# A change to a kernel

A Trainium2 kernel in Tile for eight cores. Each change is traced through the code before it is run; then its result is given, and at the end why.

## The inputs

From the reference program:

~~~python
kernel_name = 'mk_sandwich_d1_jaxref_r4_e3824c'
~~~

The reference program's inputs, by name, type and shape, before any split over the cores:

~~~text
L0_attn_x: bfloat16 [8, 1024, 512]
L0_attn_w_project: bfloat16 [1536, 512]
L0_attn_w_out: bfloat16 [512, 512]
L0_ffn_gate_w: bfloat16 [512, 64]
L0_ffn_bias: bfloat16 [64]
L0_ffn_w_gate: bfloat16 [64, 512, 192]
L0_ffn_w_up: bfloat16 [64, 512, 192]
L0_ffn_w_down: bfloat16 [64, 192, 512]
L0_ffn_ws_gate: bfloat16 [512, 192]
L0_ffn_ws_up: bfloat16 [512, 192]
L0_ffn_ws_down: bfloat16 [192, 512]
~~~

## The kernel

This version passes the check below. Parts that the changes do not touch are left out, as marked.

~~~python
import itertools
import ml_dtypes
import numpy as np
import concourse.bass as bass
from concourse import mybir
from concourse.kernels.custom_comms.mesh import (
    tile_mesh_allgather_device,
    tile_mesh_alltoall_device,
)
F32 = mybir.dt.float32
F16 = mybir.dt.float16
BF = mybir.dt.bfloat16
I32 = mybir.dt.int32
ALU = mybir.AluOpType
AF = mybir.ActivationFunctionType
AX = mybir.AxisListType
GROUPS = [list(range(8))]
CAP = 96
TAKE = (6, 6, 6, 3, 3, 2)
EPS = 1e-5
def input_shard_spec():
    cores = ("core_a", "core_b", "hbm")
    return {
        "L0_attn_x": (None, cores, None),
        "L0_ffn_w_gate": (cores, None, None),
        "L0_ffn_w_up": (cores, None, None),
        "L0_ffn_w_down": (cores, None, None),
    }
def _tables():
    i = np.arange(128)
    big = np.zeros((128, 4, 128), np.float32)
    big[:, 0] = np.eye(128)
    big[:, 1] = (i[:, None] <= i[None, :]).astype(np.float32)
    big[:, 2] = (i[:, None] < i[None, :]).astype(np.float32)
    big[:, 3, 0] = i
    big[:, 3, 64:128] = np.arange(64)[None, :] * CAP + 1
    pid = np.zeros((8, 16), np.float32)
    pid[:, 0:8] = np.eye(8)
    pid[:, 8:16] = (np.arange(8)[:, None] * 8 + np.arange(8)[None, :]) * 64
    iot = np.zeros((128, 144), np.float32)
    iot[:, 0:CAP] = np.arange(CAP)[None, :]
    iot[:, 96] = i * 128.0
    return big.reshape(128, 512), pid, np.eye(64, dtype=np.float16), iot.astype(np.float16)
def kernel(tc, ins, outs):
    nc = tc.nc
    out = outs[0]
    x_in = ins["L0_attn_x"]
    w_project = ins["L0_attn_w_project"]
    w_out = ins["L0_attn_w_out"]
    t_big, t_pid, t_eye, t_iot = _tables()
    d_big = nc.inline_tensor(t_big, name="tab_big")
    d_b16 = nc.inline_tensor(t_big[:, 0:384].astype(np.float16), name="tab_b16")
    d_bbf = nc.inline_tensor(t_big[:, 0:128].astype(ml_dtypes.bfloat16), name="tab_bbf")
    d_iot = nc.inline_tensor(t_iot, name="tab_iot")
    d_pid = nc.inline_tensor(t_pid, name="tab_pid")
    d_eye = nc.inline_tensor(t_eye, name="tab_eye")
    X2 = nc.dram_tensor("x2_rows", [8, 8, 128, 512], F16)
    CUM = nc.dram_tensor("cum_rows", [64, 64, 128], F16)
    YE = nc.dram_tensor("ye_rows", [8, 8, CAP, 512], BF)
    pid = nc.sync.partition_id()
    from contextlib import ExitStack
    with ExitStack() as es:
        pool = lambda **kw: es.enter_context(tc.tile_pool(**kw))
        cst = pool(name="cst", bufs=1)
        big = pool(name="big", bufs=3)
        ew = pool(name="ew", bufs=1)
        wk = pool(name="wk", bufs=2)
        sm = pool(name="sm", bufs=2)
        ptp = pool(name="ptp", bufs=3)
        gp = pool(name="gp", bufs=4)
        ps_s = pool(name="ps_s", bufs=2, space=bass.MemoryType.PSUM)
        ps_a = pool(name="ps_a", bufs=1, space=bass.MemoryType.PSUM)
        ps_m = pool(name="ps_m", bufs=2, space=bass.MemoryType.PSUM)
        def misc(shape, dt, name):
            return ps_m.tile(shape, dt, name=name, tag="misc")
        x_sb = cst.tile([128, 8, 512], BF, name="x_sb")
        for p in range(4):
            nc.sync.dma_start(
                out=x_sb[:, 2 * p : 2 * p + 2, :],
                in_=x_in[2 * p : 2 * p + 2].rearrange("b t h -> t b h"),
            )
        t16 = cst.tile([128, 3, 128], F16, name="t16")
        nc.scalar.dma_start(out=t16[:], in_=d_b16[:, :].rearrange("p (a b) -> p a b", a=3))
        tbf = cst.tile([128, 128], BF, name="tbf")
        nc.scalar.dma_start(out=tbf[:], in_=d_bbf[:, :])
        wq_nat = cst.tile([64, 3, 512], BF, name="wq_nat", tag="wq_oh")
        nc.scalar.dma_start(
            out=wq_nat[:],
            in_=w_project[:, :].rearrange("(t r) h -> r t h", t=3)[bass.ds(nc.scalar.partition_id() * 64, 64)],
        )
        wo_nat = cst.tile([128, 4, 512], BF, name="wo_nat", tag="wohsh")
        nc.scalar.dma_start(out=wo_nat[:], in_=w_out[:, :].rearrange("(a p) d -> p a d", p=128))
        t32 = cst.tile([128, 128], F32, name="t32")
        iot = cst.tile([128, 144], F16, name="iot")
        id16, tri_inc, tri_str = t16[:, 0, :], t16[:, 1, :], t16[:, 2, :]
        tri_lt = tri_str
        idbf = tbf[:, :]
        iota_p, e96 = t32[:, 0:1], t32[:, 64:128]
        pidt = cst.tile([128, 16], F32, name="pidt")
        esel = cst.tile([64, 8], F16, name="esel")
        bias_t = cst.tile([128, 64], BF, name="bias_t")
        gw = cst.tile([128, 4, 64], BF, name="gw")
        wsg = cst.tile([128, 4, 2, 192], BF, name="wsg")
        wsd = cst.tile([96, 2, 512], BF, name="wsd")
        def late_loads():
            nc.sync.dma_start(out=gw[:], in_=ins["L0_ffn_gate_w"][:, :].rearrange("(c p) e -> p c e", p=128))
            nc.sync.dma_start(out=bias_t[:], in_=ins["L0_ffn_bias"][:].partition_broadcast(128))
            nc.sync.dma_start(out=wsg[:, :, 0, :], in_=ins["L0_ffn_ws_gate"][:, :].rearrange("(c p) f -> p c f", p=128))
            nc.sync.dma_start(out=wsg[:, :, 1, :], in_=ins["L0_ffn_ws_up"][:, :].rearrange("(c p) f -> p c f", p=128))
            nc.sync.dma_start(out=t32[:], in_=d_big[:, 384:512])
            nc.sync.dma_start(out=iot[:], in_=d_iot[:, :])
            nc.sync.dma_start(out=pidt[:], in_=d_pid[bass.ds(pid, 1), :].partition_broadcast(128).rearrange("p a b -> p (a b)"))
            nc.sync.dma_start(out=esel[:], in_=d_eye[:, bass.ds(pid * 8, 8)])
            nc.sync.dma_start(out=wsd[:], in_=ins["L0_ffn_ws_down"][:, :].rearrange("(a p) d -> p a d", p=96))
        ones16 = cst.tile([128, 32], F16, name="ones16")
        nc.vector.memset(ones16[:], 1.0)
        zeros64 = cst.tile([64, 16], F32, name="zeros64")
        nc.vector.memset(zeros64[:], 0.0)
        mhalf = cst.tile([128, 2], F32, name="mhalf")
        nc.gpsimd.memset(mhalf[:], -0.5)
        rcs = cst.tile([128, 8, 16], F32, name="rcs")
        XT = [big.tile([128, 8, 1024], F16, name=f"xt{p}", tag="big") for p in range(4)]
        def rstd_of(mv, n, name, pool_pow=False):
            r = sm.tile([128, n, 1], F32, name=name)
            if pool_pow:
                nc.vector.tensor_scalar_add(out=r[:], in0=mv[:, :, 1:2], scalar1=EPS)
                nc.gpsimd.tensor_tensor(out=r[:], in0=r[:], in1=mhalf[:, 0:n].unsqueeze(2), op=ALU.pow)
                return r
            v = sm.tile([128, n, 1], F32, name=name + "_v")
            t = sm.tile([128, n, 1], F32, name=name + "_t")
            nc.vector.tensor_scalar_add(out=v[:], in0=mv[:, :, 1:2], scalar1=EPS)
            ri = r[:].bitcast(I32)
            nc.vector.tensor_scalar(out=ri, in0=v[:].bitcast(I32), scalar1=1, scalar2=None, op0=ALU.logical_shift_right)
            nc.vector.tensor_scalar(out=ri, in0=ri, scalar1=-1.0, scalar2=float(0x5F1FFFF9), op0=ALU.mult, op1=ALU.add)
            for c2, c1_ in ((0.703952253, 0.703952253 * 2.38924456), (0.5, 1.5)):
                nc.vector.tensor_tensor(out=t[:], in0=r[:], in1=r[:], op=ALU.mult)
                nc.vector.scalar_tensor_tensor(out=t[:], in0=t[:], scalar=-c2, in1=v[:], op0=ALU.mult, op1=ALU.mult)
                nc.vector.scalar_tensor_tensor(out=r[:], in0=t[:], scalar=c1_, in1=r[:], op0=ALU.add, op1=ALU.mult)
            return r
        def stats(srcs, name, pool_pow=False):
            n = len(srcs)
            st = sm.tile([128, n, 6], F32, name=name + "_st")
            mv = sm.tile([128, n, 2], F32, name=name + "_mv")
            for b in range(n):
                nc.vector.bn_stats(out=st[:, b, :], in_=srcs[b])
                nc.vector.bn_aggr(out=mv[:, b, :], in_=st[:, b, :])
            return mv, rstd_of(mv, n, name + "_rs", pool_pow)
        def ln1_stats(lo, hi):
            st = sm.tile([128, hi - lo, 6], F32, name=f"l1s{lo}", bufs=1)
            mv = sm.tile([128, hi - lo, 2], F32, name=f"l1m{lo}", bufs=1)
            for b in range(lo, hi):
                nc.vector.bn_stats(out=st[:, b - lo, :], in_=x_sb[:, b, :])
                nc.vector.bn_aggr(out=mv[:, b - lo, :], in_=st[:, b - lo, :])
            return mv, rstd_of(mv, hi - lo, f"l1r{lo}")
        def ln1(p, mv, rs, o):
            xn = wk.tile([128, 2, 512], F16, name="xn", tag="h16", bufs=2)
            tp = misc([128, 2, 4, 128], F16, "xtp")
            mine = wk.tile([128, 2, 512], F16, name="mine", tag="fin", bufs=4)
            for b in range(2):
                nc.vector.tensor_scalar(
                    out=xn[:, b, :], in0=x_sb[:, 2 * p + b, :], scalar1=mv[:, o + b, 0:1], scalar2=rs[:, o + b, :],
                    op0=ALU.subtract, op1=ALU.mult,
                )
                for c in range(4):
                    nc.tensor.transpose(tp[:, b, c, :], xn[:, b, c * 128 : (c + 1) * 128], id16)
            nc.scalar.copy(mine[:, 0], tp[:, 0].rearrange("p c t -> p (c t)"))
            nc.vector.tensor_copy(mine[:, 1], tp[:, 1].rearrange("p c t -> p (c t)"))
            tile_mesh_allgather_device(
                tc, XT[p][:], mine[:].rearrange("p b f -> p (b f)"), "R p f -> S p R f", replica_groups=GROUPS, stream="x"
            )
        wT = cst.tile([128, 4, 3, 64], BF, name="wT")
        woT = cst.tile([128, 8, 512], BF, name="woT")
        def prep_weights():
            tp = misc([128, 4, 3, 64], BF, "wtp")
            for c in range(4):
                for t in range(3):
                    nc.tensor.transpose(tp[:, c, t, :], wq_nat[:, t, c * 128 : (c + 1) * 128], idbf[0:64, 0:64])
            nc.scalar.copy(wT[:], tp[:])
        def prep_wout():
            for r2 in range(4):
                tp = misc([128, 2, 4, 128], BF, "wotp")
                for i in range(2):
                    r = 2 * r2 + i
# ... lines 184 to 192 left out
        def qkv(p, res):
            xv = XT[p][:].rearrange("p r (b c t) -> p r b c t", b=2, c=4)
            qk = [wk.tile([128, 1024], F16, name=f"qk{t}") for t in range(2)]
            v = wk.tile([128, 2, 8, 64], F16, name="v")
            res.extend(qk + [v])
            def proj(t, half):
                ps = misc([128, 512], F32, "qkps")
                for c in range(4):
                    for b in range(2):
                        nc.tensor.matmul(
                            ps[64 * b : 64 * b + 64, :], lhsT=wT[:, c, t, :],
                            rhs=xv[:, 4 * half : 4 * half + 4, b, c, :],
                            start=(c == 0), stop=(c == 3),
                        )
                nc.scalar.copy(qk[t][:, half * 512 : (half + 1) * 512], ps[:])
            proj(0, 0)
            yield
            proj(1, 0)
            yield
            for half in range(2):
                ps = misc([128, 2, 4, 64], F32, "vps")
                for b in range(2):
                    for r in range(4):
                        for c in range(4):
                            nc.tensor.matmul(
                                ps[:, b, r, :], lhsT=xv[:, 4 * half + r, b, c, :], rhs=wT[:, c, 2, :],
                                start=(c == 0), stop=(c == 3),
                            )
                nc.vector.tensor_copy(v[:, :, 4 * half : 4 * half + 4], ps[:])
                yield
            proj(0, 1)
            yield
            proj(1, 1)
            yield
        def attention(p, res, oXs):
            qT, kT, v = res
            oT = wk.tile([128, 1024], F16, name="oT", bufs=1)
            steps = [(qc, j) for qc in range(2) for j in range(4 * qc + 4)]
            acc = {}
            def scores(qc, j):
                q0 = max(128 * j, 512 * qc)
                w = 512 * (qc + 1) - q0
                pt = ptp.tile([128, 4, 512], F16, name="pt")
                for pr in range(2):
                    s_ps = ps_s.tile([128, 2, 512], F32, name="s_ps")
# ... lines 238 to 247 left out
                    if 128 * j >= 512 * qc:
# ... lines 249 to 251 left out
                        )
                return pt, q0 - 512 * qc, w
            def values(qc, j, pt, c0, w):
                last = 4 * qc + 3
                if j == 0:
                    acc["o"] = ps_a.tile([128, 512], F32, name="o_ps")
                    acc["l"] = ps_a.tile([128, 512], F32, name="l_ps")
# ... lines 259 to 272 left out
                if j == last:
                    lt = wk.tile([128, 16, 32], F32, name="lt", tag="f32")
# ... lines 275 to 277 left out
                    rb = wk.tile([128, 16, 32], F32, name="rb", tag="f32")
                    nc.vector.tensor_copy(rb[:], rc.to_broadcast([128, 16, 32]))
                    rl = wk.tile([128, 512], F32, name="rl", tag="f32")
# ... lines 281 to 285 left out
            for qc, j in steps:
                cur = scores(qc, j)
                if prev is not None:
                    values(*prev)
                prev = (qc, j) + cur
                yield
            values(*prev)
            oX = wk.tile([128, 8, 128], F16, name="oX", bufs=1)
            tile_mesh_alltoall_device(
                tc, oX[:], oT[:].rearrange("p (s t) -> p s t", s=8), replica_groups=GROUPS, stream="o"
            )
            oXs.append(oX)
        def attention_safe(p, res, oXs):
            qT, kT, v = res
            oT = wk.tile([128, 1024], F16, name="oT", bufs=1)
            scale = float(1.0 / np.sqrt(32.0))
            for qc in range(2):
                o_ps = ps_a.tile([128, 512], F32, name="o_ps")
                l_ps = ps_a.tile([128, 512], F32, name="l_ps")
                for bh in range(4):
                    hs = slice(32 * bh, 32 * bh + 32)
                    for qt in range(4):
                        q0 = 512 * qc + 128 * qt
                        n = q0 // 128 + 1
                        s_ps = ps_s.tile([128, 2, 512], F32, name="s_ps")
                        sv = s_ps[:].rearrange("p a b -> p (a b)")
                        for c in range((n + 3) // 4):
                            w = min(512, 128 * n - 512 * c)
                            nc.tensor.matmul(
                                s_ps[:, c, 0:w], lhsT=qT[hs, q0 : q0 + 128], rhs=kT[hs, 512 * c : 512 * c + w],
                                start=True, stop=True,
                            )
                        nc.vector.scalar_tensor_tensor(
                            out=sv[:, q0 : q0 + 128], in0=tri_lt, scalar=-1e30, in1=sv[:, q0 : q0 + 128],
                            op0=ALU.mult, op1=ALU.add,
                        )
                        nm = sm.tile([128, 1], F32, name="nm")
                        nc.vector.tensor_reduce(out=nm[:], in_=sv[:, 0 : 128 * n], axis=AX.X, op=ALU.max)
                        nc.vector.tensor_scalar(out=nm[:], in0=nm[:], scalar1=-scale, scalar2=None, op0=ALU.mult)
                        pn = ptp.tile([128, 4, 512], F16, name="pn", tag="pt")
                        pnv = pn[:].rearrange("p a b -> p (a b)")
                        nc.scalar.activation(
                            out=pnv[:, 0 : 128 * n], in_=sv[:, 0 : 128 * n], func=AF.Exp, scale=scale, bias=nm[:]
                        )
                        tp = misc([128, 8, 128], F16, "pnt")
                        for j in range(n):
                            nc.tensor.transpose(tp[:, j, :], pnv[:, 128 * j : 128 * j + 128], id16)
                        nc.vector.tensor_copy(pnv[:, 1024 : 1024 + 128 * n], tp[:, 0:n].rearrange("p a b -> p (a b)"))
                        for j in range(n):
                            pj = pnv[:, 1024 + 128 * j : 1152 + 128 * j]
                            nc.tensor.matmul(
                                l_ps[hs, 128 * qt : 128 * qt + 128], lhsT=ones16[:], rhs=pj,
                                start=(j == 0), stop=(j == n - 1), tile_position=(0, 32 * bh), skip_group_check=True,
                            )
                        for j in range(n):
                            pj = pnv[:, 1024 + 128 * j : 1152 + 128 * j]
                            nc.tensor.matmul(
                                o_ps[hs, 128 * qt : 128 * qt + 128],
                                lhsT=v[:, bh // 2, j, 32 * (bh % 2) : 32 * (bh % 2) + 32], rhs=pj,
                                start=(j == 0), stop=(j == n - 1), tile_position=(0, 32 * bh), skip_group_check=True,
                            )
                rl = wk.tile([128, 512], F32, name="rl", tag="f32")
                nc.vector.reciprocal(rl[:], l_ps[:])
                nc.vector.tensor_tensor(out=oT[:, 512 * qc : 512 * qc + 512], in0=o_ps[:], in1=rl[:], op=ALU.mult)
                yield
            oX = wk.tile([128, 8, 128], F16, name="oX", bufs=1)
            tile_mesh_alltoall_device(
                tc, oX[:], oT[:].rearrange("p (s t) -> p s t", s=8), replica_groups=GROUPS, stream="o"
            )
            oXs.append(oX)
        t_sb = cst.tile([128, 8, 512], F32, name="t_sb")
        c1 = cst.tile([128, 8], F32, name="c1")
        inc = cst.tile([64, 64], F32, name="inc")
        exc = cst.tile([64, 64], F32, name="exc")
        slot_i = cst.tile([128, 8, 6], I32, name="slot_i")
        w_k = cst.tile([128, 8, 6], F32, name="w_k")
        kf = cst.tile([128, 8, 8], F32, name="kf")
        def post(p, oXs, xo, routed):
            oX = oXs[0]
            aps = [misc([128, 512], F32, "a_ps") for _ in range(2)]
            for r in range(8):
                for b in range(2):
                    nc.tensor.matmul(
                        aps[b][:], lhsT=oX[64 * b : 64 * b + 64, r, :], rhs=woT[64 * b : 64 * b + 64, r, :],
                        start=(r == 0), stop=(r == 7),
                    )
            mv, rs = stats([a[:] for a in aps], "l2", p < 2)
            nc.vector.tensor_tensor(
                out=c1[:, 2 * p : 2 * p + 2].unsqueeze(2), in0=mv[:, :, 0:1], in1=rs[:], op=ALU.mult
            )
            for b in range(2):
                nc.vector.scalar_tensor_tensor(
                    out=t_sb[:, 2 * p + b, :], in0=aps[b][:], scalar=rs[:, b, :], in1=x_sb[:, 2 * p + b, :],
                    op0=ALU.mult, op1=ALU.add,
                )
            yield from norm2(p, xo, routed)
        def norm2(p, xo, routed):
            mv2, rs2 = stats([t_sb[:, 2 * p + b, :] for b in range(2)], "l3", p < 2)
            xn2 = wk.tile([128, 2, 512], F16, name="xn2", tag="h16", bufs=2)
            for b in range(2):
                nc.vector.tensor_scalar(
                    out=xn2[:, b, :], in0=t_sb[:, 2 * p + b, :], scalar1=mv2[:, b, 0:1], scalar2=rs2[:, b, :],
                    op0=ALU.subtract, op1=ALU.mult,
                )
            if routed:
                tile_mesh_allgather_device(
                    tc, X2[2 * p : 2 * p + 2], xn2[:], "R p b f -> S b R p f", replica_groups=GROUPS, stream="x2"
                )
            yield -4
            tp = misc([128, 4, 2, 128], F16, "x2tp")
            for b in range(2):
                for c in range(4):
                    nc.tensor.transpose(tp[:, c, b, :], xn2[:, b, c * 128 : (c + 1) * 128], id16)
            xn2T = wk.tile([128, 4, 2, 128], F16, name="xn2T", bufs=1)
            nc.vector.tensor_copy(xn2T[:], tp[:])
            xo.append(xn2T)
            yield -1
        def router(p, xo, ro):
# ... lines 404 to 408 left out
            sc = sm.tile([128, 2, 64], F32, name="sc", bufs=3)
            nc.scalar.activation(out=sc[:], in_=lg[:], func=AF.Tanh, scale=0.5)
            nc.vector.tensor_scalar(out=sc[:], in0=sc[:], scalar1=0.5, scalar2=0.5, op0=ALU.mult, op1=ALU.add)
            sb = sm.tile([128, 2, 64], F32, name="sb")
            nc.vector.tensor_tensor(out=sb[:], in0=sc[:], in1=bias_t[:].unsqueeze(1).to_broadcast([128, 2, 64]), op=ALU.add)
            g4 = sb[:].rearrange("p b (g i) -> p (b g) i", i=8)
            hi1 = sm.tile([128, 16, 4], F32, name="hi1")
            lo1 = sm.tile([128, 16, 4], F32, name="lo1")
            V = nc.vector.tensor_tensor
# ... lines 418 to 421 left out
            while n > 1:
                n //= 2
                h2 = sm.tile([128, 16, n], F32, name=f"hi_{n}")
                l2 = sm.tile([128, 16, n], F32, name=f"lo_{n}")
                m2 = sm.tile([128, 16, n], F32, name=f"mi_{n}")
# ... lines 427 to 431 left out
            gs = sm.tile([128, 2, 8], F32, name="gs")
            V(out=gs[:].rearrange("p b g -> p (b g)").unsqueeze(2), in0=hi[:], in1=lo[:], op=ALU.add)
            cmp = sm.tile([128, 2, 8, 8], F32, name="cmp")
            V(
                out=cmp[:], in0=gs[:].unsqueeze(2).to_broadcast([128, 2, 8, 8]),
                in1=gs[:].unsqueeze(3).to_broadcast([128, 2, 8, 8]), op=ALU.is_gt,
            )
            pen = sm.tile([128, 2, 8], F32, name="pen")
            nc.vector.tensor_reduce(out=pen[:].unsqueeze(3), in_=cmp[:], axis=AX.X, op=ALU.add)
            nc.vector.tensor_scalar(out=pen[:], in0=pen[:], scalar1=3.5, scalar2=-1e30, op0=ALU.is_gt, op1=ALU.mult)
            tmp = sm.tile([128, 2, 64], F32, name="tmp")
# ... lines 443 to 446 left out
            top = sm.tile([128, 2, 8], F32, name="top")
            for b in range(2):
                nc.vector.max(out=top[:, b, :], in_=tmp[:, b, :])
            sel = sm.tile([128, 2, 64], F16, name="sel", bufs=3)
# ... lines 451 to 455 left out
            cum = sm.tile([64, 2, 128], F16, name="cum")
            nc.vector.tensor_copy(cum[:], cps[:])
            cumX = sm.tile([64, 8, 256], F16, name="cumX", bufs=1)
            tile_mesh_allgather_device(
                tc, cumX[:], cum[:].rearrange("p b t -> p (b t)"), "R p f -> S p R f", replica_groups=GROUPS, stream="c"
            )
            ro.append((sc, sel, tmp, top, cumX))
            yield -3
        def totals(p, ro):
            cumX = ro[0][4]
            V = nc.vector.tensor_tensor
            cv = cumX[:].rearrange("p r (b t) -> p b r t", b=2)
            for b in range(2):
                nc.sync.dma_start(out=CUM[:, 16 * p + 8 * b : 16 * p + 8 * b + 8, :], in_=cv[:, b])
            tot = sm.tile([64, 16], F32, name="tot")
            nc.vector.tensor_copy(tot[:].rearrange("p (b r) -> p b r", b=2), cv[:, :, :, 127])
            sl = slice(16 * p, 16 * p + 16)
            nc.vector.tensor_tensor_scan(
                out=inc[:, sl], data0=tot[:], data1=zeros64[:],
                initial=(0.0 if p == 0 else inc[:, 16 * p - 1 : 16 * p]), op0=ALU.add, op1=ALU.add,
            )
            V(out=exc[:, sl], in0=inc[:, sl], in1=tot[:], op=ALU.subtract)
            yield
        def slots(p, ro):
            sc, sel, tmp, top, _ = ro[0]
            V = nc.vector.tensor_tensor
            sl = slice(16 * p, 16 * p + 16)
            wv = sm.tile([128, 2, 64], F32, name="wv")
            V(out=wv[:], in0=sc[:], in1=sel[:], op=ALU.mult)
            ws = sm.tile([128, 2, 1], F32, name="ws")
            nc.vector.tensor_reduce(out=ws[:], in_=wv[:], axis=AX.X, op=ALU.add)
            nc.vector.reciprocal(ws[:], ws[:])
            for b in range(2):
                nc.vector.tensor_scalar(out=wv[:, b], in0=wv[:, b], scalar1=ws[:, b], scalar2=2.5, op0=ALU.mult, op1=ALU.mult)
            yield
            ob = sm.tile([64, 2, 8], F32, name="ob")
            V(
                out=ob[:], in0=exc[:, sl].rearrange("p (b r) -> p b r", b=2),
                in1=pidt[0:64, 0:8].unsqueeze(1).to_broadcast([64, 2, 8]), op=ALU.mult,
            )
            obr = sm.tile([64, 2, 1], F32, name="obr")
            nc.vector.tensor_reduce(out=obr[:], in_=ob[:], axis=AX.X, op=ALU.add)
            ob16 = sm.tile([64, 2], F16, name="ob16")
            nc.vector.tensor_scalar_min(out=ob16[:].unsqueeze(2), in0=obr[:], scalar1=1024.0)
            obb = sm.tile([64, 2, 128], F16, name="obb")
            nc.vector.tensor_copy(obb[:], ob16[:].unsqueeze(2).to_broadcast([64, 2, 128]))
            pps = misc([128, 2, 64], F32, "pps")
            for b in range(2):
                nc.tensor.matmul(pps[:, b, :], lhsT=tri_str, rhs=sel[:, b, :], start=True, stop=False)
                nc.tensor.matmul(pps[:, b, :], lhsT=obb[:, b, :], rhs=id16[0:64, 0:64], start=False, stop=True)
            vld = sm.tile([128, 2, 64], F32, name="vld")
            nc.vector.tensor_scalar(out=vld[:], in0=pps[:], scalar1=float(CAP) - 0.5, scalar2=None, op0=ALU.is_lt)
            V(out=wv[:], in0=wv[:], in1=vld[:], op=ALU.mult)
            key = sm.tile([128, 2, 64], F32, name="key")
            V(out=key[:], in0=pps[:], in1=e96.unsqueeze(1).to_broadcast([128, 2, 64]), op=ALU.add)
            V(out=vld[:], in0=vld[:], in1=sel[:], op=ALU.mult)
            V(out=key[:], in0=key[:], in1=vld[:], op=ALU.mult)
            for b in range(2):
                nc.vector.max(out=kf[:, 2 * p + b, :], in_=key[:, b, :])
            kp = kf[:, 2 * p : 2 * p + 2, 0:6]
            nc.vector.tensor_scalar(
                out=slot_i[:, 2 * p : 2 * p + 2, :], in0=kp, scalar1=1.0, scalar2=0.0, op0=ALU.subtract, op1=ALU.max
            )
            yield
            eq = sm.tile([128, 2, 6, 64], F32, name="eq", bufs=1)
            V(
                out=eq[:], in0=key[:].unsqueeze(2).to_broadcast([128, 2, 6, 64]),
                in1=kp.unsqueeze(3).to_broadcast([128, 2, 6, 64]), op=ALU.is_equal,
            )
            yield
            V(out=eq[:], in0=eq[:], in1=wv[:].unsqueeze(2).to_broadcast([128, 2, 6, 64]), op=ALU.mult)
            nc.vector.tensor_reduce(out=w_k[:, 2 * p : 2 * p + 2, :].unsqueeze(3), in_=eq[:], axis=AX.X, op=ALU.add)
            yield
        def glu(dst, g_ap, u_ap, shape, tag):
            th = wk.tile(shape, F32, name="th" + tag, bufs=1)
            nc.scalar.activation(out=th[:], in_=g_ap, func=AF.Tanh, scale=0.5)
            h1 = th
            nc.vector.scalar_tensor_tensor(out=h1[:], in0=th[:], scalar=1.0, in1=g_ap, op0=ALU.add, op1=ALU.mult)
            nc.vector.scalar_tensor_tensor(out=dst, in0=h1[:], scalar=0.5, in1=u_ap, op0=ALU.mult, op1=ALU.mult)
        def shared_h(p, xo):
            xn2T = xo[0]
            for ft in range(2):
                ps = misc([96, 2, 256], F32, "shp")
                for gu in range(2):
                    for c in range(4):
                        nc.tensor.matmul(
                            ps[:, gu, :], lhsT=wsg[:, c, gu, 96 * ft : 96 * ft + 96],
                            rhs=xn2T[:, c].rearrange("p b t -> p (b t)"), start=(c == 0), stop=(c == 3),
                        )
                glu(hsh[:, p, ft].rearrange("p b t -> p (b t)"), ps[:, 0], ps[:, 1], [96, 256], "s")
                yield
        xgT = cst.tile([128, 8, 4, CAP], F16, name="xgT")
        def dispatch(nt):
            S = CAP
            cumt = cst.tile([64, 8, 128], F16, name="cumt")
            nc.sync.dma_start(out=cumt[0:nt], in_=CUM[bass.ds(pid * 8, 8), 0:nt, :].rearrange("e i t -> i e t"))
            i16 = sm.tile([64, 2, nt], F16, name="i16")
            nc.vector.tensor_scalar_min(out=i16[:, 0, :], in0=exc[:, 0:nt], scalar1=1024.0)
            nc.vector.tensor_scalar_min(out=i16[:, 1, :], in0=inc[:, 0:nt], scalar1=1024.0)
            bps = misc([nt, 2, 8], F32, "bps")
            for a in range(2):
                nc.tensor.matmul(bps[:, a, :], lhsT=i16[:, a, :], rhs=esel[:], start=True, stop=True)
            ei = sm.tile([nt, 2, 8], F16, name="ei")
            nc.vector.tensor_copy(ei[:], bps[:])
            te = sm.tile([nt, 8, 2], F16, name="te")
            nc.vector.tensor_copy(te[:, :, 0], iot[0:nt, 96:97].to_broadcast([nt, 8]))
            nc.vector.tensor_copy(te[:, :, 1], bps[:, 0, :])
            oh = cst.tile([64, 8, S], F16, name="oh", tag="wq_oh")
            oh2 = cst.tile([64, 8, S], F16, name="oh2")
            io = iot[0:nt, 0:S].unsqueeze(1).to_broadcast([nt, 8, S])
            nc.vector.tensor_tensor(
                out=oh[0:nt], in0=io, in1=ei[:, 0, :].unsqueeze(2).to_broadcast([nt, 8, S]), op=ALU.is_ge
            )
            nc.vector.tensor_tensor(
                out=oh2[0:nt], in0=io, in1=ei[:, 1, :].unsqueeze(2).to_broadcast([nt, 8, S]), op=ALU.is_ge
            )
            nc.vector.tensor_tensor(out=oh[0:nt], in0=oh[0:nt], in1=oh2[0:nt], op=ALU.subtract)
            yield -2
            tps = misc([S, 8, 2], F32, "tps")
            for j in range(8):
                nc.tensor.matmul(tps[:, j, :], lhsT=oh[0:nt, j, :], rhs=te[:, j, :], start=True, stop=True)
            need = sm.tile([S, 8], F32, name="need")
            nc.vector.tensor_scalar(
                out=need[:].unsqueeze(2), in0=tps[:, :, 1:2], scalar1=-1.0, scalar2=iota_p[0:S], op0=ALU.mult, op1=ALU.add
            )
            tb = sm.tile([S, 8], F32, name="tb")
            nc.vector.tensor_copy(tb[:].unsqueeze(2), tps[:, :, 0:1])
            cnt = sm.tile([S, 8], F32, name="cnt")
            for h in range(2):
                cp = misc([S, 4, 128], F32, "cp")
                for i in range(4):
                    j = 4 * h + i
                    nc.tensor.matmul(cp[:, i, :], lhsT=oh[0:nt, j, :], rhs=cumt[0:nt, j, :], start=True, stop=True)
                for i in range(4):
                    j = 4 * h + i
                    jk = sm.tile([S, 128], F16, name="jk")
                    nc.vector.tensor_scalar(
                        out=jk[:], in0=cp[:, i, :], scalar1=need[:, j : j + 1], scalar2=0.0, op0=ALU.is_le, op1=ALU.add,
                        accum_out=cnt[:, j : j + 1],
                    )
            nc.vector.tensor_tensor(out=cnt[:], in0=cnt[:], in1=tb[:], op=ALU.add)
            tok = sm.tile([S, 8], I32, name="tok")
            nc.vector.tensor_scalar_min(out=tok[:], in0=cnt[:], scalar1=float(nt * 128 - 1))
            xg = cst.tile([S, 8, 512], F16, name="xg")
            xflat = X2[:, :, :, :].rearrange("b r t h -> (b r t) h")
            for j in range(8):
                nc.gpsimd.indirect_dma_start(
                    out=xg[:, j, :], out_offset=None, in_=xflat,
                    in_offset=bass.IndirectOffsetOnAxis(ap=tok[:, j : j + 1], axis=0),
                )
            xgs[:] = [xg]
            yield
        xgs = []
        wts = []
        def load_weights(part):
            if part == 0:
                wd = big.tile([96, 8, 2, 512], BF, name="wd", tag="big")
                wga = big.tile([128, 5, 2, 4, 192], BF, name="wga", tag="big")
                wgb = ew.tile([128, 3, 2, 4, 192], BF, name="wgb")
                wts.extend([wd, wga, wgb])
            wd, wga, wgb = wts
            for j in range(8):
                wgu = wga[:, j] if j < 5 else wgb[:, j - 5]
                nc.sync.dma_start(out=wgu[:, 0], in_=ins["L0_ffn_w_gate"][j].rearrange("(c p) f -> p c f", p=128))
                nc.sync.dma_start(out=wgu[:, 1], in_=ins["L0_ffn_w_up"][j].rearrange("(c p) f -> p c f", p=128))
                nc.sync.dma_start(out=wd[:, j], in_=ins["L0_ffn_w_down"][j].rearrange("(a p) d -> p a d", p=96))
        def experts():
            ye = cst.tile([CAP, 8, 512], BF, name="ye")
            xg = xgs[0]
            wd, wga, wgb = wts
            hs = {}
            def turn(j2):
                tp = ps_s.tile([128, 2, 4, 128], F16, name="xgtp", tag="s_ps")
                for i in range(2):
                    for c in range(4):
                        nc.tensor.transpose(
                            tp[:, i, c, 0:CAP], xg[:, 2 * j2 + i, c * 128 : (c + 1) * 128], id16[0:CAP, 0:CAP]
                        )
                if j2 % 2:
                    nc.vector.tensor_copy(xgT[:, 2 * j2 : 2 * j2 + 2], tp[:, :, :, 0:CAP])
                else:
                    nc.scalar.copy(xgT[:, 2 * j2 : 2 * j2 + 2], tp[:, :, :, 0:CAP])
            def up(j):
                wgu = wga[:, j] if j < 5 else wgb[:, j - 5]
                ps = misc([96, 2, 2, CAP], F32, "eps")
                for gu in range(2):
                    for ft in range(2):
                        for c in range(4):
                            nc.tensor.matmul(
                                ps[:, gu, ft, :], lhsT=wgu[:, gu, c, 96 * ft : 96 * ft + 96], rhs=xgT[:, j, c, :],
                                start=(c == 0), stop=(c == 3),
                            )
                hs[j] = wk.tile([96, 2, CAP], BF, name="he")
                glu(hs[j][:], ps[:, 0], ps[:, 1], [96, 2, CAP], "e")
            def down(j):
                dp = ps_a.tile([CAP, 512], F32, name="dps", tag=("o_ps", "l_ps")[j % 2])
                for ft in range(2):
                    nc.tensor.matmul(dp[:], lhsT=hs[j][:, ft, :], rhs=wd[:, j, ft, :], start=(ft == 0), stop=(ft == 1))
                nc.scalar.copy(ye[:, j, :], dp[:])
                lo = {1: 0, 3: 2, 5: 4, 6: 6, 7: 7}.get(j)
                if lo is not None:
                    tile_mesh_allgather_device(
                        tc, YE[:, lo : j + 1, :, :], ye[:, lo : j + 1, :], "R p j f -> S R j p f",
                        replica_groups=GROUPS, stream="y",
                    )
            turn(0)
            up(0)
            yield
            for j in range(8):
                if j % 2 == 0 and j < 6:
                    turn(j // 2 + 1)
                if j < 7:
                    up(j + 1)
                    yield
                down(j)
                yield
        def gathers(ti, n):
            yflat = YE[:, :, :, :].rearrange("r j s h -> (r j s) h")
            g = big.tile([128, 2, 6, 512], BF, name="g", tag="big") if ti % 2 == 0 else gtiles[0]
            gtiles[:] = [g]
            for k in range(n):
                nc.gpsimd.indirect_dma_start(
                    out=g[:, ti % 2, k, :], out_offset=None, in_=yflat,
                    in_offset=bass.IndirectOffsetOnAxis(ap=slot_i[:, ti, k : k + 1], axis=0),
                )
            return g
        gtiles = []
        outs_n = [0]
        def final(ti, n, g=None):
            p, b = divmod(ti, 2)
            fin = wk.tile([128, 512], BF, name="fin", tag="fin", bufs=4)
            yp = misc([128, 512], F32, "yp")
            for ft in range(2):
                nc.tensor.matmul(
                    yp[:], lhsT=hsh[:, p, ft, b, :], rhs=wsd[:, ft, :], start=(ft == 0), stop=(ft == 1 and n == 0),
                )
            for k in range(n):
                dk = gp.tile([128, 128], F16, name="dk")
                nc.vector.tensor_scalar_mul(out=dk[:], in0=id16, scalar1=w_k[:, ti, k : k + 1])
                nc.tensor.matmul(yp[:], lhsT=dk[:], rhs=g[:, b, k, :], start=False, stop=(k == n - 1))
            mv, rs = stats([yp[:]], "l4")
            cc = sm.tile([128, 1], F32, name="cc")
            nc.vector.scalar_tensor_tensor(
                out=cc[:], in0=mv[:, 0, 0:1], scalar=rs[:, 0, :], in1=c1[:, ti : ti + 1], op0=ALU.mult, op1=ALU.add
            )
            u = wk.tile([128, 512], F32, name="u", tag="f32")
            nc.vector.scalar_tensor_tensor(
                out=u[:], in0=yp[:], scalar=rs[:, 0, :], in1=t_sb[:, ti, :], op0=ALU.mult, op1=ALU.add
            )
            nc.vector.tensor_scalar(out=fin[:], in0=u[:], scalar1=cc[:], scalar2=None, op0=ALU.subtract)
            yield
            outX = (
                cst.tile([128, 8, 512], BF, name="outXa", tag="xg") if outs_n[0] % 2 == 0
                else ew.tile([128, 8, 512], BF, name="outXb", tag="wgb")
            )
            outs_n[0] += 1
            tile_mesh_allgather_device(
                tc, outX[:], fin[:], "R p f -> S p R f", replica_groups=GROUPS, stream="f"
            )
            nc.sync.dma_start(out=out[ti].rearrange("(r t) h -> t r h", t=128), in_=outX[:])
            yield
        def guard(bad):
            mm = sm.tile([128, 2], F32, name="mm", bufs=1)
            rv = rcs[:].rearrange("p a b -> p (a b)")
            nc.vector.tensor_reduce(out=mm[:, 0:1], in_=rv, axis=AX.X, op=ALU.min)
            nc.vector.tensor_reduce(out=mm[:, 1:2], in_=rv, axis=AX.X, op=ALU.max)
            nc.vector.tensor_scalar(out=mm[:, 0:1], in0=mm[:, 0:1], scalar1=1.0 / 30000.0, scalar2=None, op0=ALU.is_ge)
            ok = sm.tile([128, 2], F16, name="ok", bufs=1)
            nc.vector.scalar_tensor_tensor(
                out=ok[:, 0:1], in0=mm[:, 1:2], scalar=1000.0, in1=mm[:, 0:1], op0=ALU.is_le, op1=ALU.mult
            )
            kk = sm.tile([128, 4], F32, name="kk", bufs=1)
            nc.vector.tensor_scalar(out=kk[:, 0:1], in0=kf[:, 3, 3:4], scalar1=0.5, scalar2=None, op0=ALU.is_le)
            for i, (b, k) in enumerate(((4, 3), (5, 2))):
                nc.vector.scalar_tensor_tensor(
                    out=kk[:, i + 1 : i + 2], in0=kf[:, b, k : k + 1], scalar=0.5, in1=kk[:, i : i + 1],
                    op0=ALU.is_le, op1=ALU.mult,
                )
            nc.vector.tensor_copy(ok[:, 1:2], kk[:, 2:3])
            nc.vector.scalar_tensor_tensor(
                out=ok[0:64, 1:2], in0=inc[:, 47:48], scalar=CAP - 0.5, in1=kk[0:64, 2:3], op0=ALU.is_ge, op1=ALU.mult
            )
            fp = misc([1, 2, 16], F32, "fps")
            nc.tensor.matmul(fp[:, 0, :], lhsT=ok[:, 0:1], rhs=ones16[:, 0:16], start=True, stop=True)
            nc.tensor.matmul(fp[:, 1, :], lhsT=ok[:, 1:2], rhs=ones16[:, 0:16], start=True, stop=True)
            fs = sm.tile([1, 2, 16], F32, name="fs", bufs=1)
            nc.vector.tensor_copy(fs[:], fp[:])
            fX = sm.tile([1, 8, 32], F32, name="fX", bufs=1)
            tile_mesh_allgather_device(
                tc, fX[:], fs[:].rearrange("p a b -> p (a b)"), "R p f -> S p R f", replica_groups=GROUPS, stream="g"
            )
            yield -4
            lo = sm.tile([1, 2], F32, name="lo", bufs=1)
            nc.vector.tensor_reduce(
                out=lo[:].unsqueeze(2), in_=fX[:].rearrange("p r (a b) -> p a r b", a=2)[:, :, :, 0], axis=AX.X, op=ALU.min
            )
            nc.vector.tensor_scalar(out=lo[:], in0=lo[:], scalar1=127.5, scalar2=None, op0=ALU.is_lt)
            nc.vector.scalar_tensor_tensor(
                out=bad[:], in0=lo[:, 0:1], scalar=2.0, in1=lo[:, 1:2], op0=ALU.mult, op1=ALU.add
            )
            yield
        def whole_again():
            m0 = ln1_stats(0, 2)
            m1 = ln1_stats(2, 8)
            xs = []
            for p in range(4):
                XT[p] = big.tile([128, 8, 1024], F16, name=f"xt{p}", tag="big")
                if p == 0:
                    ln1(0, *m0, 0)
                else:
                    ln1(p, *m1, 2 * p - 2)
                r_, o_, x_, q_ = [], [], [], []
                run(qkv(p, r_), attention_safe(p, r_, o_), post(p, o_, x_, True), router(p, x_, q_), totals(p, q_))
                run(slots(p, q_), shared_h(p, x_))
            experts_again()
        def experts_again():
            wts.clear()
            load_weights(0)
            run(dispatch(64), experts())
            for ti in range(8):
                run(final(ti, 6, gathers(ti, 6)))
        def route_rest():
            x_, q_ = [], []
            run(norm2(3, x_, True), router(3, x_, q_), totals(3, q_), slots(3, q_))
            experts_again()
        step = [0]
        lanes = []
        def pri(gen, off):
            while True:
                with tc.high_priority(off):
                    r = next(gen, "end")
                if r == "end":
                    return
                yield r
        def until(n):
            yield n
        def lane(rate, *gens):
            lanes.append([rate, 0.0, 0, itertools.chain(*gens)])
        def advance(lane_):
            r = next(lane_[3], "end")
            if r == "end":
                lanes.remove(lane_)
                return False
            if r is not None:
                lane_[2] = step[0] - r if r < 0 else r
            return True
        def weave(main):
            for _ in main:
                for la in list(lanes):
                    la[1] = min(la[1] + la[0], max(la[0], 1.0) + 1.0)
                    while la[1] >= 1.0 and la[2] <= step[0]:
                        la[1] -= 1.0
                        if not advance(la):
                            break
                step[0] += 1
        def drain():
            while lanes:
                for la in list(lanes):
                    advance(la)
        def run(*gens):
            for _ in itertools.chain(*gens):
                pass
        res = [[] for _ in range(4)]
        oXs = [[] for _ in range(4)]
        xo = [[] for _ in range(4)]
        ro = [[] for _ in range(4)]
        gs = {}
        bad = sm.tile([1, 1], I32, name="bad", bufs=1)
        def gather_all():
            for ti, n in enumerate(TAKE):
                gs[ti] = gathers(ti, n)
                yield
        def finals():
            for ti, n in enumerate(TAKE):
                yield from final(ti, n, gs[ti])
        engines = {mybir.EngineType.Pool, mybir.EngineType.SP, mybir.EngineType.PE}
        HP = 400
        with tc.manual_schedule(engines=engines):
            with tc.high_priority():
                prep_weights()
                m0 = ln1_stats(0, 2)
                ln1(0, *m0, 0)
                m1 = ln1_stats(2, 8)
                for p in range(1, 4):
                    ln1(p, *m1, 2 * p - 2)
            late_loads()
            run(qkv(0, res[0]))
            prep_wout()
            hsh = cst.tile([96, 4, 2, 2, 128], BF, name="hsh", tag="wohsh")
            lane(1, qkv(1, res[1]))
            weave(attention(0, res[0], oXs[0]))
            lane(2, until(12 + 2), pri(post(0, oXs[0], xo[0], True), HP), pri(router(0, xo[0], ro[0]), HP), shared_h(0, xo[0]), pri(totals(0, ro[0]), HP))
            lane(0.7, qkv(2, res[2]))
            weave(attention(1, res[1], oXs[1]))
            load_weights(0)
            lane(
                2, until(24 + 2), pri(post(1, oXs[1], xo[1], True), HP), pri(router(1, xo[1], ro[1]), HP),
                shared_h(1, xo[1]), pri(totals(1, ro[1]), HP),
            )
            lane(0.7, qkv(3, res[3]))
            weave(attention(2, res[2], oXs[2]))
            lane(
                2, until(36 + 2), pri(post(2, oXs[2], xo[2], True), HP), pri(router(2, xo[2], ro[2]), HP),
                shared_h(2, xo[2]), pri(totals(2, ro[2]), HP), pri(dispatch(48), HP),
            )
            weave(attention(3, res[3], oXs[3]))
            drain()
            lane(1, slots(0, ro[0]), slots(1, ro[1]), slots(2, ro[2]), guard(bad))
            lane(1, pri(experts(), HP), pri(gather_all(), HP))
            lane(1, post(3, oXs[3], xo[3], False), shared_h(3, xo[3]))
            drain()
            lane(1, final(6, 0), final(7, 0), finals())
            drain()
        rv = nc.values_load(bad[0:1, 0:1], min_val=0, max_val=3)
        with tc.If(rv >= 2):
            whole_again()
        with tc.If(rv == 1):
            route_rest()
~~~

## The check

Each version is built for the chip and then run in the instruction-level simulator with its race detector on. The run must end, and the outputs must be finite and agree with the reference within bounds. A version can fail by a data race, a semaphore race, a deadlock, NaN or inf, wrong values, a read of memory that it has not written, or a refusal by the build. The simulator fills memory that was never written with NaN and refuses most reads of bytes that still belong to an earlier tile. Tile gives a tile its slot at its first write; tiles of one tag take their slots in the order in which the code first writes them, while other ready work may be reordered; a deadlock over slots is found when the kernel is built. The race detector takes semaphore waits and drains, with what follows from them, as order. Queue order serves between TensorE's matmuls and transposes, except in the row-tile case below; on another engine it does not order a compute instruction's write after an earlier compute instruction's read, whatever the distance. It also counts as data races, when nothing orders them, two engines on one PSUM bank and 32-partition quadrant, reads included; two matmuls from different row tiles of one tiling mode into one bank and quadrant; and two Pool instructions in which different Q7 cores both read or both write the same 16 partitions, the cores being counted from each operand's start partition. A wait on an engine's compute instruction covers its earlier compute instructions. Most reads of SBUF or PSUM bytes last written under another tensor's name are refused, padding included.

## Change 1, to the kernel above

~~~diff
--- before.py
+++ after.py
@@ -3,6 +3,8 @@
 import numpy as np
 import concourse.bass as bass
 from concourse import mybir
+from concourse.libnrt import PhysicalAddress
+from concourse.replica_groups import get_dma_mask_from_physical, logical_to_physical_core_id
 from concourse.kernels.custom_comms.mesh import (
     tile_mesh_allgather_device,
     tile_mesh_alltoall_device,
@@ -16,7 +18,7 @@
 AX = mybir.AxisListType
 GROUPS = [list(range(8))]
 CAP = 96
-TAKE = (6, 6, 6, 3, 3, 2)
+TAKE = (6, 6, 6, 3, 3, 2, 0, 0)
 EPS = 1e-5
 def input_shard_spec():
     cores = ("core_a", "core_b", "hbm")
@@ -681,6 +683,7 @@
             return g
         gtiles = []
         outs_n = [0]
+        out_tags = ("xg", "wgb", "ye")
         def final(ti, n, g=None):
             p, b = divmod(ti, 2)
             fin = wk.tile([128, 512], BF, name="fin", tag="fin", bufs=4)
@@ -703,17 +706,33 @@
                 out=u[:], in0=yp[:], scalar=rs[:, 0, :], in1=t_sb[:, ti, :], op0=ALU.mult, op1=ALU.add
             )
             nc.vector.tensor_scalar(out=fin[:], in0=u[:], scalar1=cc[:], scalar2=None, op0=ALU.subtract)
-            yield
-            outX = (
-                cst.tile([128, 8, 512], BF, name="outXa", tag="xg") if outs_n[0] % 2 == 0
-                else ew.tile([128, 8, 512], BF, name="outXb", tag="wgb")
-            )
-            outs_n[0] += 1
-            tile_mesh_allgather_device(
-                tc, outX[:], fin[:], "R p f -> S p R f", replica_groups=GROUPS, stream="f"
-            )
-            nc.sync.dma_start(out=out[ti].rearrange("(r t) h -> t r h", t=128), in_=outX[:])
-            yield
+            return fin
+        def send(items):
+            bufs = []
+            for ti, fin in items:
+                tag = out_tags[outs_n[0] % len(out_tags)]
+                outs_n[0] += 1
+                pl = ew if tag == "wgb" else cst
+                bufs.append(pl.tile([128, 8, 512], BF, name=f"outX_{tag}", tag=tag))
+            with tc.collective(
+                replica_groups=GROUPS, shared_outs=[o[:] for o in bufs], sems=len(items), stream=f"f{items[0][0]}"
+            ) as cc:
+                for arm in tc.SwitchCoreId([mybir.EngineType.Pool, mybir.EngineType.SP]):
+                    rank = arm.logical % 8
+                    first = arm.logical - rank
+                    phys = [logical_to_physical_core_id(first + r, arm.node_id_4) for r in range(8)]
+                    masks = [get_dma_mask_from_physical(q, phys[0]) for q in phys]
+                    to = PhysicalAddress.from_phys(phys[0], node_id=arm.node_id_4)
+                    for n, (ti, fin) in enumerate(items):
+                        cc.remote_dma(
+                            bufs[n][:, rank, :], fin[:], remote_sem=cc.sems[n], pid=to.pnc, routing_id=to.rid,
+                            dma_engine_mask=masks[rank],
+                        )
+                    if rank == 0:
+                        for n in range(len(items)):
+                            cc.wait_inc(cc.sems[n], sum(bin(m).count("1") for m in masks), acquire=[bufs[n][:]])
+                        for n, (ti, fin) in enumerate(items):
+                            nc.sync.dma_start(out=out[ti].rearrange("(r t) h -> t r h", t=128), in_=bufs[n][:])
         def guard(bad):
             mm = sm.tile([128, 2], F32, name="mm", bufs=1)
             rv = rcs[:].rearrange("p a b -> p (a b)")
@@ -767,17 +786,29 @@
                 r_, o_, x_, q_ = [], [], [], []
                 run(qkv(p, r_), attention_safe(p, r_, o_), post(p, o_, x_, True), router(p, x_, q_), totals(p, q_))
                 run(slots(p, q_), shared_h(p, x_))
-            experts_again()
         def experts_again():
             wts.clear()
             load_weights(0)
             run(dispatch(64), experts())
-            for ti in range(8):
-                run(final(ti, 6, gathers(ti, 6)))
+            outputs((6,) * 8)
+        def outputs(take):
+            g, fin = {}, {}
+            def need(ti):
+                if take[ti] and ti not in g:
+                    g[ti] = gathers(ti, take[ti])
+            order = [(6, 7), (0, 1), (2, 3), (4, 5)]
+            for n, pair in enumerate(order):
+                for ti in pair:
+                    need(ti)
+                for ti in pair:
+                    if len(take) > ti:
+                        fin[ti] = final(ti, take[ti], g.get(ti))
+                if n < 3:
+                    need(order[n + 1][0])
+                send([(ti, fin[ti]) for ti in pair])
         def route_rest():
             x_, q_ = [], []
             run(norm2(3, x_, True), router(3, x_, q_), totals(3, q_), slots(3, q_))
-            experts_again()
         step = [0]
         lanes = []
         def pri(gen, off):
@@ -821,13 +852,6 @@
         ro = [[] for _ in range(4)]
         gs = {}
         bad = sm.tile([1, 1], I32, name="bad", bufs=1)
-        def gather_all():
-            for ti, n in enumerate(TAKE):
-                gs[ti] = gathers(ti, n)
-                yield
-        def finals():
-            for ti, n in enumerate(TAKE):
-                yield from final(ti, n, gs[ti])
         engines = {mybir.EngineType.Pool, mybir.EngineType.SP, mybir.EngineType.PE}
         HP = 400
         with tc.manual_schedule(engines=engines):
@@ -861,13 +885,14 @@
             weave(attention(3, res[3], oXs[3]))
             drain()
             lane(1, slots(0, ro[0]), slots(1, ro[1]), slots(2, ro[2]), guard(bad))
-            lane(1, pri(experts(), HP), pri(gather_all(), HP))
+            lane(1, pri(experts(), HP))
             lane(1, post(3, oXs[3], xo[3], False), shared_h(3, xo[3]))
             drain()
-            lane(1, final(6, 0), final(7, 0), finals())
-            drain()
+            outputs(TAKE)
         rv = nc.values_load(bad[0:1, 0:1], min_val=0, max_val=3)
         with tc.If(rv >= 2):
             whole_again()
         with tc.If(rv == 1):
             route_rest()
+        with tc.If(rv >= 1):
+            experts_again()
~~~

### Trace

1. The diff, in order.
   - Imports: three address helpers.
   - `TAKE`: six entries become eight, the last two 0.
   - `out_tags`: names tags `xg`, `wgb`, `ye`.
   - `final`: becomes a plain function returning `fin`; loses its allgather and output DMA.
   - `send`: new. Up to two `outX` tiles, one collective, `sems=len(items)`, streams `f6`, `f0`, `f2`, `f4`, per-core arms on Pool and SP.
   - `whole_again` and `route_rest`: lose `experts_again()`, which goes to a third `tc.If(rv >= 1)`.
   - `outputs`: orders gathers, finals and sends.
   - `gather_all`, `finals` and their lanes go.

2. Is `final` still a generator anywhere? Both of its `yield` lines are in the removed block, so `fin[ti] = final(...)` runs at once and returns a tile. The old callers, `run(final(...))` and `lane(1, final(6, 0), ...)`, are removed. Closed.

3. Main pass of `outputs(TAKE)`.
   - n=0: `take[6]` and `take[7]` are 0, so no gather; finals 6 and 7 take `g=None` with n=0. The shared matmul stops on `ft == 1 and n == 0`, so `g` is never touched. Then `need(0)`, then send of (6, 7).
   - n=1: tile 0 is present; `need(1)` uses `gtiles[0]`, which is tile 0's `g`. Finals 0 and 1, then `need(2)`.
   - n=3: `need(4)` was done; `need(5)` shares it; finals 4 and 5; no further gather.
   - Each odd `ti` follows its even partner before another `g` is made. Only `k < take[ti]` is read, which is exactly what was gathered. Closed.

4. Does the tag `big` (3 slots) close a cycle? The sequence is xt0 to xt3, `wga`, `wd`, g0, g2, g4. After the experts, `wd` and `wga` have no readers left. g0 is written before the first send and needs no output buffer. g2 and g4 can take the weights' slots. In the fallback the sequence is g6, g0, g2, g4. The fourth needs an earlier release: finals 6 and 7 precede g4's first gather in program order. No held tile waits for a later one.

5. Are four `fin` slots enough? A pair takes two, and its send is coded before the next pair's finals. The third pair takes the first pair's slots, whose last reader is the first send. `mine` shares the tag but is finished by then. The PSUM `yp` uses `misc`, two slots, each read by `stats` and the `u` operation before reuse. Nothing waits on a later send.

6. Output tags, hand run of `outs_n % 3`: pair (6, 7) takes `xg`, `wgb`; (0, 1) takes `ye`, `xg`; (2, 3) takes `wgb`, `ye`; (4, 5) takes `xg`, `wgb`. No pair repeats a tag, so two live tiles never want one slot inside a send. Size: outX is 8·512·2 = 8192 bytes per partition; `xg` and `ye` are 8192, `wgb` is 3·2·4·192·2 = 9216. There is no growth. The old tiles were on 96 partitions, but the language reserves the bytes on all 128.

7. Could a peer write `outX_ye` while core 0 still sends from `ye`? `ye` is read by the last `y` allgather, and `pl.tile(..., tag=tag)` makes the new tile follow that reader. The peers' side is carried by `shared_outs=[o[:] for o in bufs]`, the declaration by which a collective announces a buffer before peers write it. The same declaration serves `xg` in pair two, after core 0's output DMA has read pair one. The internals are not printed, so the closure rests on that declaration.

8. Semaphore counts. Each core r issues one `remote_dma` per item under `masks[rank]`, aimed at `to.pnc`, core 0, with `cc.sems[n]`. Core 0 waits for `sum(bin(m).count("1") for m in masks)`, the eight masks' total. Is a partial sum able to pass? Item 0 and item 1 have separate semaphores, so neither can fill the other's count; the Trainium skill warns of exactly that when two DMAs in flight share one semaphore. Core 0 sends to itself too, as no arm is excluded, so its mask belongs in the sum. On cores 1 to 7 nothing increments and nothing waits. The equality of mask bits and increments follows the call's own interface.

9. Does the output DMA have an order after arrival? `acquire=[bufs[n][:]]` names the whole tile, both waits stand before `nc.sync.dma_start`, and the DMA reads `bufs[n]`. All eight slices `[:, rank, :]` are written, one per core, so no unwritten byte is read. The rearrange `(r t) h -> t r h` with t=128 matches [128, 8, 512].

10. Can the cores block one another? A nonzero core waits at least for its `fin` and core 0's readiness. Core 0's readiness for pair n needs its own earlier output DMAs, which need earlier arrivals. `need(order[n + 1][0])` is issued before the send, and its YE data came from the `y` collectives, finished independently. The dependence goes backwards in pair number, so no cycle appears.

11. Fallback. For rv of 2 or 3, `whole_again` then `experts_again`; for 1, `route_rest` then `experts_again`; the same work as before. `whole_again` still fills X2, CUM, `slot_i`, `w_k`, `hsh` for all tiles. `dispatch(64)` makes a fresh `xg`, `ye` follows the main pass's outX on that tag, and `outs_n` continues at 8, giving `ye`, `xg`, again distinct. Streams f6 onward recur after the earlier waits. All cores share the allgathered flag, so all enter together.

12. Only the `rank == 0` arm writes `out`; seven cores lose the write that the allgather gave them. Would their copies be compared? No printed line shows an output specification: `input_shard_spec` names inputs only. The full result is complete on core 0. This stays an open risk, with missing or NaN output as its form.

13. Left-out lines in `attention`, `router`, `scores`, `values`, `prep_wout` are untouched and decide nothing here.

14. Weighing: gathers, slots, counts and fallback all close. The riskiest new access is the peers' write into core 0's reused `outX_ye` and `outX_xg`, closed by `shared_outs` with the tag's slot order, and its read, closed by `wait_inc(... acquire=[bufs[n][:]])`. The unwritten outputs of cores 1 to 7 are the remaining doubt. The forecast is that the version passes.

Verdict before the run: it passes the check (chance of passing: 69 in 100).

### Result

The version passed the check.

## Why change 1 passed

A near version read memory that it had not written, or went out of bounds:

~~~text
concourse.bass_interp.WorkerFailure: Worker process crashed during simulation: 4 (exit code 1), 5 (exit code 1), 6 (exit code 1), 7 (exit code 1), 8 (exit code 1)
Worker 4 raised RuntimeError: Attempt to read data for sbuf tensor outX_xg_2992 (id: 343) accessed memory that's potentially conflicting with
- xg_2390 (line 601, id: 261)
(The other workers' errors are in this exception's `raised`, and on stderr.)
~~~

From that version to this one:

~~~diff
--- before.py
+++ after.py
@@ -716,7 +716,7 @@
                 bufs.append(pl.tile([128, 8, 512], BF, name=f"outX_{tag}", tag=tag))
             with tc.collective(
-                replica_groups=GROUPS, shared_outs=[o[:] for o in bufs], sems=len(items), stream="f"
+                replica_groups=GROUPS, shared_outs=[o[:] for o in bufs], sems=len(items), stream=f"f{items[0][0]}"
             ) as cc:
-                for arm in tc.SwitchCoreId([mybir.EngineType.Pool]):
+                for arm in tc.SwitchCoreId([mybir.EngineType.Pool, mybir.EngineType.SP]):
                     rank = arm.logical % 8
                     first = arm.logical - rank
@@ -732,6 +732,6 @@
                         for n in range(len(items)):
                             cc.wait_inc(cc.sems[n], sum(bin(m).count("1") for m in masks), acquire=[bufs[n][:]])
-            for n, (ti, fin) in enumerate(items):
-                nc.sync.dma_start(out=out[ti].rearrange("(r t) h -> t r h", t=128), in_=bufs[n][:])
+                        for n, (ti, fin) in enumerate(items):
+                            nc.sync.dma_start(out=out[ti].rearrange("(r t) h -> t r h", t=128), in_=bufs[n][:])
         def guard(bad):
             mm = sm.tile([128, 2], F32, name="mm", bufs=1)
@@ -893,6 +893,6 @@
         with tc.If(rv >= 2):
             whole_again()
-        with tc.If(rv == 0):
+        with tc.If(rv == 1):
             route_rest()
-        with tc.If(rv >= 0):
+        with tc.If(rv >= 1):
             experts_again()
~~~

The easiest place to break is the output DMA. Every push goes to `PhysicalAddress.from_phys(phys[0], ...)`, into `bufs[n][:, rank, :]`, so only core 0's `outX` tiles are ever filled. On the other seven cores the `outX_xg` slot still holds the bytes of `xg`.

The passing code issues `nc.sync.dma_start(out=out[ti]..., in_=bufs[n][:])` inside `if rank == 0:`, with SP added to `tc.SwitchCoreId`. The near version issued it after the join, on all eight cores. Its message names that read: `outX_xg_2992` conflicting with `xg_2390`, in worker 4; workers 5 to 8 crashed too, but their messages are not printed. Tag `xg` is the first in `out_tags`, so this is likely the first send, pair (6, 7). Why the remaining workers are not listed is not shown. The stream name and the `tc.If` conditions differ too, but neither keeps cores 1 to 7 from that read.

The rule that decides is the stated check: most reads of SBUF or PSUM bytes last written under another tensor's name are refused.

On core 0 the read is ordered by `cc.wait_inc(..., acquire=[bufs[n][:]])`. It executes nothing itself, but the later DMA reading `bufs[n]` waits for the sum of all eight masks. Each item has its own semaphore, and eight ranks fill all eight slices. `out_tags` gives each pair two different slots. The chip was not run.

The trace in hindsight. The forecast was right. Steps 8, 9 and 12 together carry it: all pushes target core 0, all eight slices are filled there, and only that arm reads them. The trace never asked what the same DMA would read on cores 1 to 7, which is the risk the near version met.

Step 8, "Core 0 waits for", and step 9, "both waits stand before", are false as mechanism: `cc.wait_inc` only declares the count and holds no engine. The DMA waits because it reads a tile listed in `acquire`. Step 8's "On cores 1 to 7 nothing increments and nothing waits" is false too: the join pads the counts of those arms up to core 0's total, and the end of the kernel waits for every announced count. Step 6's "The old tiles were on 96 partitions" holds for `xg` and `ye` but not for `wgb`, which has 128; its conclusion stands.

Step 7 rested on `shared_outs`, whose internals are not printed. The pass settles, in the simulator, step 7's doubt and step 12's: output written by core 0 alone satisfies the check. Whether the `rv >= 1` fallback ran is not shown.

To carry over. When an allgather becomes a push to one core and the other cores do not write the destination tile themselves, check that every later read of it is confined to that core's arm and names a tile in `acquire`; elsewhere a reused slot still holds its earlier tile.
